# A change to a kernel

A Trainium2 kernel in raw Bass. Each change is traced through the code before it is run; then its result is given, and at the end why.

## The inputs

The reference program's inputs, by name, type and shape:

~~~text
x: float32 [16, 512, 128]
adj: float32 [512, 512]
L0_gnn_Wg0: float32 [128, 128]
L0_gnn_bg0: float32 [128]
L0_gnn_Wg1: float32 [128, 128]
L0_gnn_bg1: float32 [128]
L0_gnn_Wih: float32 [4, 512, 128]
L0_gnn_Whh: float32 [4, 512, 128]
L0_gnn_bih: float32 [4, 512]
L0_gnn_bhh: float32 [4, 512]
L1_gnn_alpha_train: float32 [512]
L1_gnn_w: float32 [128, 128]
L1_gnn_d: float32 [128]
L1_gnn_fc_in_w: float32 [128, 128]
L1_gnn_fc_in_b: float32 [128]
L2_gnn_W1: float32 [128, 128]
L2_gnn_b1: float32 [128]
L2_gnn_W2: float32 [128, 128]
L2_gnn_b2: float32 [128]
L3_gnn_W_lin: float32 [128, 128]
L3_gnn_W_val: float32 [128, 128]
L3_gnn_a: float32 [4, 32]
L3_gnn_W_out: float32 [128, 128]
L3_gnn_src: int32 [256]
L3_gnn_dst: int32 [256]
~~~

## The kernel

This version passes the check below. Parts that the changes do not touch are left out, as marked.

~~~python
from contextlib import ExitStack
import concourse.bass as bass
from concourse import mybir
F32 = mybir.dt.float32
I32 = mybir.dt.int32
ALU = mybir.AluOpType
ACT = mybir.ActivationFunctionType
AX = mybir.AxisListType
ds = bass.ds
P = 128
N = 512
C = N // P
B = 16
D = 128
TINY = 1e-30
HOUSE = N - 2
class Link:
    def __init__(self, eng, sem, lag=0):
        self.eng, self.sem, self.lag, self.n = eng, sem, lag, 0
    def __call__(self, ins):
        self.n += 1
        ins.then_inc(self.sem, 1)
        if self.n > self.lag:
            self.eng.wait_ge(self.sem, self.n - self.lag)
    def start(self, ins):
        self.n += 1
        ins.then_inc(self.sem, 1)
    def wait(self, back=0):
        self.eng.wait_ge(self.sem, self.n - back)
    def flush(self):
        self.eng.wait_ge(self.sem, self.n)
    def now(self, ins):
        self.n += 1
        ins.then_inc(self.sem, 1)
        self.flush()
    def restart(self):
        self.eng.sem_clear(self.sem)
        self.n = 0
def magnitude(dve, out, x):
    return dve.scalar_tensor_tensor(out=out, in0=x, scalar=-1.0, in1=x, op0=ALU.mult, op1=ALU.max)
def take(eng, sem, n=1):
    eng.wait_ge(sem, n)
    eng.sem_inc(sem, -n)
def allocators(nc, ctx):
    def sb(name, shape, dt=F32):
        return ctx.enter_context(nc.sbuf_tensor(name, shape, dt))
    def ps(name, shape, dt=F32):
        return ctx.enter_context(nc.psum_tensor(name, shape, dt))
    def sem(name):
        return ctx.enter_context(nc.semaphore(name))
    return sb, ps, sem
def laplacian(nc, k, adj, x, ins):
    with ExitStack() as ctx:
        sb, ps, sem = allocators(nc, ctx)
# ... lines 55 to 74 left out
            def get(to, name, view):
                sp.dma_start(to, view(ins[name])).then_inc(k.weights_loaded, 16)
# ... lines 77 to 96 left out
        def _(pool):
            link = Link(pool, pool_link)
            link(pool.memset(k.ones[:], 1.0))
            pool.affine_select(out=k.ident[:], in_=k.ones[:], compare_op=ALU.is_equal, fill=0.0, base=0,
                               pattern=[[-1, P]], channel_multiplier=1).then_inc(consts, 1)
            pool.iota(k.iota[:], pattern=[[1, N]], base=0, channel_multiplier=0,
                      allow_small_or_imprecise_dtypes=True).then_inc(consts, 1)
            pool.iota(k.node[:], pattern=[[P, C]], base=0, channel_multiplier=1,
                      allow_small_or_imprecise_dtypes=True).then_inc(consts, 1)
# ... lines 106 to 121 left out
        def _(act):
            act.wait_ge(deg_ready, 1)
            act.activation(sums[:, 5, :], sums[:, 4, :], ACT.Sqrt).then_inc(root_ready, 1)
# ... lines 125 to 165 left out
NB = 32
DELTA = 2.0 ** -50
def tridiagonal(nc, k):
    with ExitStack() as ctx:
        sb, ps, sem = allocators(nc, ctx)
        BF16 = mybir.dt.bfloat16
        PARTS = 3
        A = sb("A", [P, C, N])
# ... lines 174 to 176 left out
        first = sb("first", [P, C, N])
# ... lines 178 to 194 left out
        side = sb("side", [P, C])
# ... lines 196 to 236 left out
        pos = {}
        def window(c, start, steps):
            return vwv[:, c].rearrange("p j t -> p (j t)")[:, 8 + start:8 + start + 4 * steps]
        def norm_of(n):
            return totals[:, 2:4] if n >= 3 else change[:, 0, 0:2]
        @block.vector
        def _(dve):
            did = [0]
            def mark(ins, *name):
                did[0] += 1
                ins.then_inc(dve_did, 1)
                pos[name] = did[0]
            def after(*name):
                dve.wait_ge(dve_did, pos[name])
            def after_all():
                dve.wait_ge(dve_did, did[0])
# ... lines 253 to 277 left out
            def split(p, c0):
                if c0 == C - 1:
                    return
                o = c0 * P
                n_casts = sum(2 * (C - pc0) for pp, _, _, pc0 in panels if pp < p and pc0 < C - 1)
                for i, r in enumerate(range(c0, C)):
                    dve.wait_ge(cast_ready, n_casts + i + 1)
                    mark(dve.tensor_tensor(rest[:, r, o:N], A[:, r, o:N], parts[:, 0, r, o:N], ALU.subtract), "rest", p, r)
                for i, r in enumerate(range(c0, C)):
                    dve.wait_ge(cast_ready, n_casts + (C - c0) + i + 1)
                    mark(dve.tensor_tensor(parts[:, 2, r, o:N], rest[:, r, o:N], parts[:, 1, r, o:N], ALU.subtract),
                         "split", p)
            rows_made = [0]
            def step(j, row, c0, last):
# ... lines 292 to 300 left out
                w = vwv[:, c0:C, 2 + j, 1]
                def scaled(out, first_pair, count, by):
                    return dve.tensor_tensor(out.rearrange("p c (j t) -> p c j t", t=2),
                                             vwv[:, c0:C, 2 + first_pair:2 + first_pair + count, 0:2],
                                             by.rearrange("p (j t) -> p j t", t=2).unsqueeze(1).broadcast_to([P, n, count, 2]),
                                             ALU.mult)
                def pair_terms():
                    dve.wait_ge(coef_ready, row - row // NB)
                    mark(scaled(prod[:, c0:C, 0:2 * j], 0, j, coef[:, 0:2 * j]), "prod")
# ... lines 310 to 409 left out
            for p, base, steps, c0 in panels:
# ... lines 411 to 415 left out
                dve.wait_ge(turned_ready, p + 1)
                dve.wait_ge(half_ready, base + steps)
                dve.tensor_copy(vw_t[0:4 * steps, o:N], change[0:4 * steps, 0, o:N]).then_inc(sides_ready, 1)
                if c0 < C - 1:
                    dve.wait_ge(parts_ready, base + steps)
                after_all()
                dve.sem_clear(dve_did)
# ... lines 423 to 443 left out
        def _(pool):
# ... lines 445 to 450 left out
            for t, value in ((k.refl, 0.0), (k.tau, 0.0), (k.off, 0.0), (tiny, TINY * 1e-6)):
                pool.memset(t[:], value).then_inc(set_up, 1)
            for p, base, steps, c0 in panels:
                n = C - c0
                pool.wait_ge(opened, p + 1)
                link(pool.memset(x_rest[:], 0.0))
                for j in range(steps):
# ... lines 458 to 467 left out
                    pool.wait_ge(dve_did, pos["whole", row])
                    pool.tensor_tensor(side[:, c0:C], side[:, c0:C], whole, ALU.add).then_inc(side_ready, 1)
                    if n > 1:
                        pool.wait_ge(x0_ready, row + 1)
# ... lines 472 to 476 left out
        def _(pe):
            def norm(j, c0):
                n = C - c0
                if n >= 3:
                    pe.matmul(norm_of(n), k.ones[:], xx_sum[:], start=True, stop=True).then_inc(norm_ready, 1)
                    return
                for c in range(c0, C):
                    last = pe.matmul(norm_of(n), vwv[:, c, j % 2, 1:2].broadcast_to([P, P]), vwv[:, c, j % 2, 1:3],
                                     start=(c == c0), stop=(c == C - 1))
                last.then_inc(norm_ready, 1)
            def coefs(row, j):
                pe.wait_ge(newest_ready, row - row // NB)
                pe.wait_ge(dve_did, pos["on_pairs", row])
                used = 2 * j + 2 * min(j, 2)
                pe.matmul(coef[:, 0:used], k.ones[:], on_pairs_sum[:, 0:used], start=True, stop=True).then_inc(coef_ready, 1)
            def row_of(row, count):
                c = (row + 1) // P
                pe.matmul(row_e[:, 0:2 * count].rearrange("p (j t) -> p j t", t=2), first[:, c, row:row + 1].broadcast_to([P, P]),
                          vwv[:, c, 2:2 + count, 1:3], start=True, stop=True).then_inc(row_ready, 1)
            def products(c0, rows):
                for r in rows:
                    for c in range(c0, C):
                        for i in range(PARTS):
                            last = pe.matmul(product[:, r, 0:PARTS], parts[:, i, c, r * P:(r + 1) * P], x_parts[:, c, :],
                                             start=(c == c0 and i == 0), stop=(c == C - 1 and i == PARTS - 1))
                return last
            changed = 0
            pe.wait_ge(opened, 1)
            for p, base, steps, c0 in panels:
# ... lines 506 to 542 left out
                o = c0 * P
                pe.wait_ge(vt_ready, base + steps)
                pe.wait_ge(dve_did, pos["w", base + steps - 1])
                for i in range(2):
                    for c in range(c0, C):
# ... lines 548 to 555 left out
            for c in range(C):
                pe.matmul(change[:, 0, c * P:(c + 1) * P], k.ones[:], first[:, c, 0:P], start=True, stop=True)
            pe.matmul(change[:, 1, 0:P], k.ones[:], first[:, 0, P:2 * P], start=True, stop=True).then_inc(set_up, 1)
        @block.scalar
        def _(act):
            def casts(p, c0, where):
                if c0 == C - 1:
                    return
                o = c0 * P
                for r in range(c0, C):
                    if p:
                        act.wait_ge(dve_did, pos["changed", p, r])
                    act.copy(parts[:, 0, r, o:N], A[:, r, o:N]).then_inc(cast_ready, 1)
                for r in range(c0, C):
                    act.wait_ge(dve_did, pos["rest", p, r])
                    act.copy(parts[:, 1, r, o:N], rest[:, r, o:N]).then_inc(cast_ready, 1)
            act.wait_ge(set_up, 5)
            act.wait_ge(opened, 1)
            for p, base, steps, c0 in panels:
                n = C - c0
                casts(p, c0, None)
                for j in range(steps):
                    row = base + j
                    if j == 0:
# ... lines 580 to 583 left out
                    act.activation(root[:], norm_of(n)[:, 0:1], ACT.Sqrt, bias=tiny[:]).then_inc(root_ready, 1)
                    act.copy(vwv[:, c0:C, 1 - j % 2, 2], first[:, c0:C, row + 1]).then_inc(e_ready, 1)
                    act.wait_ge(dve_did, pos["tau", row])
                    act.activation(vwv[:, c0:C, 2 + j, 0:3:2], v[:, c0:C].unsqueeze(2).broadcast_to([P, n, 2]), ACT.Copy,
                                   scale=tau).then_inc(vt_ready, 1)
                    act.wait_ge(vt_ready, row + 1)
                    act.activation(vt_half[:, c0:C], vwv[:, c0:C, 2 + j, 0], ACT.Copy, scale=0.5).then_inc(half_ready, 1)
                    if j + 1 < steps:
                        act.wait_ge(dve_did, pos["ae_old" if j else "ae", row])
                        act.copy(prod_e[:, c0:C, 0], A[:, c0:C, row + 2]).then_inc(column_ready, 1)
                    if n > 1:
                        act.wait_ge(dve_did, pos["x", row + 1])
                        act.copy(x_parts[:, c0:C, 0], vwv[:, c0:C, 1 - j % 2, 1]).then_inc(x0_ready, 1)
                    if j + 1 < steps:
                        c, new = (row + 2) // P, min(j + 1, 2)
                        act.wait_ge(dve_did, pos["w", row])
                        act.activation(on_pairs_sum[:, 2 * j + 2:2 * j + 2 + 2 * new].rearrange("p (j t) -> p j t", t=2),
                                       vwv[:, c, 3 + j - new:3 + j, 1:3], ACT.Copy, scale=first[:, c, row + 1:row + 2])\
                            .then_inc(newest_ready, 1)
                act.wait_ge(turned_ready, p + 1)
                act.copy(wv_t[0:4 * steps, c0 * P:N], change[0:4 * steps, 1, c0 * P:N]).then_inc(sides_ready, 1)
                act.activation(k.off[:, base:base + steps], off_panel[:, 0:steps], ACT.Copy, scale=-1.0)
                act.copy(k.tau[:, base:base + steps], tau_panel[:, 0:steps])
                act.copy(k.refl[:, c0:C, base:base + steps], vwv[:, c0:C, 2:2 + steps, 0])
                act.wait_ge(opened, p + 2)
                act.drain().then_inc(panel_kept, 1)
ROUNDS = 3
CUTS = 15
BLOCK = 8
SPLITS = (N // 32, N // 16, N // 8, N // 4, N // 2)
WEIGHT_LOADS = 23
class Unit:
    def __init__(self, n, s, nb, nw, first, slot, t, gate0):
        self.n, self.s, self.nb, self.nw, self.first, self.slot, self.t, self.gate0 = n, s, nb, nw, first, slot, t, gate0
        self.size = nb * nw
        self.gates = [g for g in range(4) if t or g != 1]
        self.last = t == s - 1
def recurrent_units():
    units, gate = [], 0
    for s, nb in ((1, 1), (2, 2), (3, 2), (4, 4)):
        for i in range(B // nb // 2):
            for t in range(s):
                for slot in range(2):
                    u = Unit(len(units), s, nb, N // s, (2 * i + slot) * nb, slot, t, gate)
                    gate += len(u.gates)
                    units.append(u)
    return units
def eigenvalues_and_recurrence(nc, k):
    L = C * CUTS
    H = N // 2
    BLOCKS = (1 + ROUNDS) * H // BLOCK
    BF16 = mybir.dt.bfloat16
    EXPONENT, TOP = 0x7F800000, 0x7F000000
    BITS = 6
    with ExitStack() as ctx:
        sb, ps, sem = allocators(nc, ctx)
        rows = sb("rows2", [P, 2, H])
        off2 = sb("off2", [P, 2, H])
        span = sb("span", [P, N])
        bound = sb("bound", [P, 1])
        width = sb("width", [P, 1])
        steps = sb("steps", [P, CUTS])
        size2 = sb("size2", [P, 2, 2, L], I32)
        size = sb("size", [P, 2, L], I32)
        poly = sb("poly", [P, 2, 2, BLOCK + 2, L])
        sign = sb("signs", [P, 2, 2, BLOCK + 1, L], BF16)
        agree = sb("agree", [P, 2, BLOCK * L], BF16)
        identb = sb("identb", [P, P], BF16)
        zero = sb("zero", [P, BLOCK * L], BF16)
        count = sb("count", [P, L])
        need = sb("need", [P, C])
        need_row = sb("need_row", [P, N], BF16)
        half_count = sb("half_count", [P, L])
        one = sb("one_bf16", [P, 1], BF16)
        number = sb("number", [P, L])
        whole = sb("whole", [P, 1])
        passed = sb("passed", [P, BITS, N], BF16)
        meet = sb("meet", [P, 4, L])
        fewer = sb("fewer", [P, C, CUTS])
        moved = sb("moved", [P, C])
        wih_t = k.u[:].rearrange("p s (g d) -> p (s g) d", d=D)
        whh_t = k.u_t[:].rearrange("p s (g d) -> p (s g) d", d=D)
        wih = k.h[:, 0:4, :].rearrange("p s (g d) -> p (s g) d", d=D)
        whh = k.h[:, 4:8, :].rearrange("p s (g d) -> p (s g) d", d=D)
        square = k.h[:, 8, :].rearrange("p (i d) -> p i d", d=D)
        stack = k.h[0:36, 9, 0:P]
        spread, hidden = k.adj[:, 0:2, :], k.adj[:, 2:4, :]
        mixed, part = k.vec[:, 0:2, :], k.vec[:, 2:4, :]
        conv_bias = sb("gc_bias", [P, D])
        rowsum = sb("rowsum", [1, N])
        gate = sb("gate", [P, 2, 4, N])
        cell = sb("cell", [P, 2, N])
        squashed = sb("squashed", [P, 2, N])
        state = sb("state", [P, 2, N])
        total = ps("total", [P, N])
        both = ps("both_signs", [P, 2, N])
        lanes = ps("lanes", [P, N])
        ring = ps("gate_ps", [P, 4, N])
        cut = lanes[:, 0:L].rearrange("p (g j) -> p g j", j=CUTS)
        term = lanes[:, L:3 * L].rearrange("p (w l) -> p w l", w=2)
        all_passed = lanes[:, 3 * L:3 * L + C]
# ... lines 685 to 715 left out
        FUNCS = (ACT.Sigmoid, ACT.Sigmoid, ACT.Tanh, ACT.Sigmoid)
        COST_IH = {1: 0.9, 2: 1.2, 3: 1.2, 4: 1.5}
        shares = []
        def windows(u):
            return k.h[:, u.first:u.first + u.nb, u.t:u.t + u.s * (u.nw - 1) + 1:u.s]
        def written(u):
            before = [v.n for v in units if v.s == u.s - 1 and v.last and v.first < u.first + u.nb and u.first < v.first + v.nb]
            return max(before) + 1
        @block.tensor
        def _(pe):
# ... lines 726 to 752 left out
            def convolution():
                for i in range(B + 3):
# ... lines 755 to 762 left out
                    if 0 <= b < B:
# ... lines 764 to 768 left out
                        pe.matmul(ring[:, 1, :], k.w[:, 0, :], spread[:, b % 2, :], start=True, stop=False)
                        pe.matmul(ring[:, 1, :], k.rows[0:1, 0, :], rowsum[:], start=False, stop=True).then_inc(conv_ready[1], 1)
                        yield 1, 1.8
                    b = i - 2
# ... lines 773 to 810 left out
            def background():
                yield from weights()
                yield from convolution()
                yield from recurrence()
# ... lines 815 to 817 left out
            def rows_of(b, way, s):
                return sign[:, b, way, s:s + BLOCK, :].rearrange("p s l -> p (s l)")
# ... lines 820 to 853 left out
        def _(act):
# ... lines 855 to 900 left out
            def squash(u):
                act.wait_ge(cell_ready, u.n + 1)
                act.activation(squashed[:, u.slot, 0:u.size], cell[:, u.slot, 0:u.size], ACT.Tanh).then_inc(tanh_ready, 1)
            def recurrence():
                act.wait_ge(bias_added, 1)
                for u in units:
                    w = (u.s - 1) * 4
                    for p, g in enumerate(u.gates):
                        act.wait_ge(gates_ready, u.gate0 + p + 1)
                        if p == 0 and u.n >= 2:
                            act.wait_ge(state_ready, u.n - 1)
                        act.activation(gate[:, u.slot, g, 0:u.size], ring[:, (u.gate0 + p) % 4, 0:u.size], FUNCS[g],
                                       bias=k.gate_bias[:, w + g:w + g + 1]).then_inc(gates_read, 1)
                        if p == 0 and u.n:
                            squash(units[u.n - 1])
                        yield 1
                squash(units[-1])
            def background():
                yield from weights()
                yield from convolution()
                yield from recurrence()
            work = background()
            pieces = 0
            for j in range(BLOCKS):
                b = j % 2
                take(act, poly_full)
                take(act, sign_free)
                act.activation(sign[:, b], poly[:, b, :, 1:BLOCK + 2, :], ACT.Sign).then_inc(sign_full, 1)
                act.drain().then_inc(poly_free, 1)
                while j and pieces < shares[j - 1]:
                    pieces += next(work)
                take(act, both_full)
                take(act, agree_free)
                act.activation(agree[:], both[:, :, 0:BLOCK * L], ACT.Abs).then_inc(agree_full, 1)
            for n in work:
                pieces += n
        @block.gpsimd
        def _(pool):
            link = Link(pool, pool_link)
            pool.wait_ge(cols_ready, 1)
            pool.tensor_tensor(k.gate_bias[:], k.cols[:, 0:16], k.cols[:, 16:32], ALU.add).then_inc(bias_added, 1)
            pool.wait_ge(bias_ready, 2)
            for b in range(B):
                pool.wait_ge(conv_done[2], b + 1)
                here = mixed[:, b % 2, :].rearrange("p (c d) -> p c d", d=D)
                pool.tensor_tensor(here, here, conv_bias[:].unsqueeze(1).broadcast_to([P, C, D]), ALU.add).then_inc(mixed_ready, 1)
            def state_of(u):
                pool.wait_ge(tanh_ready, u.n + 1)
                og, th = gate[:, u.slot, 3, 0:u.size], squashed[:, u.slot, 0:u.size]
                if u.last:
                    pool.tensor_tensor(windows(u), og.rearrange("p (b w) -> p b w", w=u.nw),
                                       th.rearrange("p (b w) -> p b w", w=u.nw), ALU.mult).then_inc(state_ready, 1)
                else:
                    pool.tensor_tensor(state[:, u.slot, 0:u.size], og, th, ALU.mult).then_inc(state_ready, 1)
            for u in units:
                if u.n:
                    state_of(units[u.n - 1])
                ig, fg, gg, og = (gate[:, u.slot, g, 0:u.size] for g in range(4))
                c, ab = cell[:, u.slot, 0:u.size], part[:, u.slot, 0:u.size]
                pool.wait_ge(gates_read, u.gate0 + len(u.gates))
                if u.n >= 2:
# ... lines 962 to 970 left out
        def _(dve):
# ... lines 972 to 980 left out
            link(magnitude(dve, span[:], k.diag[:]))
            link(magnitude(dve, k.work[:], k.off[:]))
            link(dve.tensor_tensor(span[:], span[:], k.work[:], ALU.add))
            link(dve.tensor_tensor(span[:, 1:N], span[:, 1:N], k.work[:, 0:N - 1], ALU.add))
            link(dve.tensor_reduce(bound[:], span[:], AX.X, ALU.max))
            link(dve.tensor_scalar(bound[:], bound[:], TINY, None, ALU.add))
            link(dve.tensor_scalar(width[:], bound[:], 2.002 / (P * L + 1), None, ALU.mult))
            link(dve.memset(k.lam[:], 0.0))
            link(dve.tensor_scalar(bound[:], bound[:], -1.0007, None, ALU.mult))
            link(dve.tensor_scalar(k.lam[:], k.lam[:], bound[:], None, ALU.add))
            link(dve.tensor_scalar(need[:], k.node[:], -2.0, float(N), ALU.mult, ALU.add))
            link(dve.tensor_scalar(need_row[:], k.iota[:], -1.0, float(H), ALU.mult, ALU.add))
            link(dve.memset(one[:], 1.0))
            link(dve.tensor_scalar(whole[:], k.node[:, 0:1], float(L), None, ALU.mult))
            link(dve.tensor_scalar(number[:], k.iota[:, 1:L + 1], whole[:], None, ALU.add))
            link(dve.tensor_scalar(flat, number[:], width[:], bound[:], ALU.mult, ALU.add))
            dve.nop().then_inc(total_clear, 1)
            take(dve, poly_free)
            link.restart()
            pair = Link(dve, dve_link, lag=1)
            def sweep():
                link(dve.memset(poly[:, 0, :, 0, :], 0.0))
                link(dve.memset(poly[:, 0, :, 1, :], 1.0))
                link.restart()
                for i in range(H // BLOCK // 4):
                    for turn in range(4):
                        b = turn % 2
                        for s in range(BLOCK):
                            row = i * (4 * BLOCK) + (turn * BLOCK + s)
                            last = s == BLOCK - 1
                            for way in range(2):
                                pair(dve.scalar_tensor_tensor(out=term[:, way, :], in0=flat, scalar=rows[:, way, row:row + 1],
                                                              in1=poly[:, b, way, s + 1, :], op0=ALU.subtract, op1=ALU.mult))
                            if last:
                                pair(dve.tensor_scalar(size2[:], poly[:, b, :, s:s + 2, :].bitcast(I32), EXPONENT, None,
                                                       ALU.bitwise_and))
                            for way in range(2):
                                pair(dve.scalar_tensor_tensor(out=poly[:, b, way, s + 2, :], in0=poly[:, b, way, s, :],
                                                              scalar=off2[:, way, row:row + 1], in1=term[:, way, :],
                                                              op0=ALU.mult, op1=ALU.subtract))
                                if last and way == 0:
                                    pair(dve.tensor_tensor(size[:], size2[:, :, 0, :], size2[:, :, 1, :], ALU.max))
                                elif last:
                                    pair(dve.tensor_scalar(size[:], size[:], -1.0, float(TOP), ALU.mult, ALU.add))
                        pair.flush()
                        dve.nop().then_inc(poly_full, 1)
                        newest = poly[:, b, :, BLOCK:BLOCK + 2, :]
                        take(dve, poly_free)
                        pair.now(dve.tensor_tensor(poly[:, 1 - b, :, 0:2, :], newest,
                                                   size[:].bitcast(F32).unsqueeze(2).broadcast_to([P, 2, 2, L]), ALU.mult))
                    pair.restart()
                p0, p1, r0, r1 = (poly[:, 0, way, s, :] for way in range(2) for s in range(2))
                e = k.off[:, H - 1:H]
                m = [meet[:, j, :] for j in range(4)]
                link(dve.tensor_tensor(m[0], r1, p1, ALU.mult))
                link(dve.scalar_tensor_tensor(out=m[1], in0=r0, scalar=e, in1=p0, op0=ALU.mult, op1=ALU.mult))
                link(dve.tensor_scalar(m[1], m[1], e, None, ALU.mult))
                link(dve.tensor_tensor(m[0], m[0], m[1], ALU.subtract))
                for j, y in ((0, m[0]), (1, r0), (2, p1), (3, r1)):
                    link(dve.tensor_scalar(m[j], y, 0.0, 2.0, ALU.is_ge, ALU.mult))
                    link(dve.tensor_scalar(m[j], m[j], -1.0, None, ALU.add))
                link(dve.tensor_tensor(m[0], m[0], m[2], ALU.mult))
                link(dve.tensor_tensor(m[0], m[0], m[3], ALU.subtract))
                link(dve.tensor_tensor(m[0], m[0], m[1], ALU.mult))
                take(dve, total_ready)
                link(dve.tensor_reduce(count[:], total[:, 0:BLOCK * L].rearrange("p (s l) -> p l s", l=L), AX.X, ALU.add))
                dve.nop().then_inc(total_clear, 1)
                link(dve.scalar_tensor_tensor(out=count[:], in0=count[:], scalar=float(-N), in1=m[0],
                                              op0=ALU.add, op1=ALU.add))
            sweep()
            link(dve.tensor_scalar(half_count[:], count[:], 0.5, None, ALU.mult))
            link.restart()
            for l in range(L):
                if l >= BITS:
                    dve.wait_ge(passed_read, l - BITS + 1)
                dve.tensor_scalar(passed[:, l % BITS, :], need_row[:], half_count[:, l:l + 1], None, ALU.is_le)\
                    .then_inc(passed_ready, 1)
            dve.wait_ge(passed_read, L)
            pair.now(dve.scalar_tensor_tensor(out=k.lam[:], in0=all_passed, scalar=width[:], in1=k.lam[:],
                                              op0=ALU.mult, op1=ALU.add))
            pair.restart()
            with dve.Fori(0, ROUNDS) as _:
                link(dve.tensor_scalar(width[:], width[:], 1.0 / (CUTS + 1), None, ALU.mult))
                link(dve.tensor_scalar(steps[:], k.iota[:, 1:CUTS + 1], width[:], None, ALU.mult))
                link(dve.tensor_tensor(cut, steps[:].unsqueeze(1).broadcast_to([P, C, CUTS]),
                                       k.lam[:].unsqueeze(2).broadcast_to([P, C, CUTS]), ALU.add))
                link.restart()
                sweep()
                link(dve.tensor_tensor(fewer[:], count[:].rearrange("p (g j) -> p g j", g=C),
                                       need[:].unsqueeze(2).broadcast_to([P, C, CUTS]), ALU.is_ge))
                link(dve.tensor_reduce(moved[:], fewer[:], AX.X, ALU.add))
                link(dve.scalar_tensor_tensor(out=k.lam[:], in0=moved[:], scalar=width[:], in1=k.lam[:],
                                              op0=ALU.mult, op1=ALU.add))
                link.restart()
            link(dve.tensor_scalar(width[:], width[:], 0.5, None, ALU.mult))
            link(dve.tensor_scalar(k.lam[:], k.lam[:], width[:], None, ALU.add))
STEPS = 8
def diffusion_terms(nc, k):
    dt = 1.0 / STEPS
    from math import comb
    with ExitStack() as ctx:
        sb, ps, sem = allocators(nc, ctx)
        half = sb("half", [P, N])
        keep = sb("keep", [P, N])
        scaled = sb("scaled_w", [P, D])
        W = sb("W", [P, D])
        power = sb("power", [P, STEPS + 1, D])
        pi = sb("pi", [P, STEPS + 1, D])
        dcol = sb("dcol", [P, 1])
        S, q, M = k.S, k.M, k.M
        bank = ps("diff_ps", [P, 8, N])
# ... lines 1092 to 1097 left out
        def _(dve):
            link = Link(dve, dve_link)
            dve.wait_ge(sig, 1)
            link(dve.tensor_scalar(half[:], half[:], 0.5 * dt, None, ALU.mult))
            link(dve.tensor_tensor(S[:], k.adj_t[:], half[:].unsqueeze(1).broadcast_to([P, C, N]), ALU.mult))
            link(dve.tensor_scalar(keep[:], half[:], -1.0, 1.0 - dt, ALU.mult, ALU.add))
            for c in range(C):
                here = slice(c * P, (c + 1) * P)
                link(dve.tensor_tensor(keep[:, here], keep[:, here], k.ident[:], ALU.mult))
                link(dve.tensor_tensor(S[:, c, here], S[:, c, here], keep[:, here], ALU.add))
            link(dve.tensor_scalar(dcol[:], k.cols[:, 34:35], 0.0, 1.0, ALU.max, ALU.min))
            link(dve.tensor_scalar(scaled[:], k.sq_t[:, 0, :], dcol[:], dt, ALU.mult, ALU.mult))
            link(dve.tensor_copy(power[:, 0, :], k.ident[:]))
            ready.append(link.n)
# ... lines 1112 to 1133 left out
        def _(act):
            act.activation(half[:], k.alpha[:], ACT.Sigmoid).then_inc(sig, 1)
        @block.tensor
        def _(pe):
            pe.wait_ge(dve_link, ready[1])
            pe.matmul(bank[:, 0, 0:D], k.sq_t[:, 0, :], scaled[:], start=True, stop=True).then_inc(pe_done, 1)
            for j in range(2, STEPS + 1):
                pe.wait_ge(dve_link, ready[j])
                pe.matmul(bank[:, j % 2, 0:D], W[:], power[:, j - 1, :], start=True, stop=True).then_inc(pe_done, 1)
            pe.wait_ge(dve_link, ready[STEPS + 2])
            for i in range(STEPS + 1):
                pe.matmul(bank[:, 2 + i // 4, (i % 4) * D:(i % 4 + 1) * D], k.w[:, 4, :], pi[:, i, :], start=True, stop=True)
                last = pe.matmul(bank[0:1, 5 + i // 4, (i % 4) * D:(i % 4 + 1) * D], k.cols[:, 33:34], pi[:, i, :],
                                 start=True, stop=True)
            last.then_inc(pe_done, 1)
def vectors_and_diffusion(nc, k):
    with ExitStack() as ctx:
        sb, ps, sem = allocators(nc, ctx)
        S2, S3 = k.u_t, sb("S3", [P, C, N])
        moved = sb("moved_x", [P, 2, 4, N])
# ... lines 1154 to 1176 left out
        def _(pool):
            pool.wait_ge(top_ready, 1)
            pool.partition_all_reduce(one[:, 1:2], one[:, 0:1], P, bass.bass_isa.ReduceOp.max).then_inc(tops_ready, 1)
        ORDER = [("turn", c) for c in range(C)] + [("once", b) for b in range(4)]
        ORDER += [("square", c) for c in range(C)] + [("twice", b) for b in range(4)]
# ... lines 1182 to 1203 left out
        def held(q, g, c):
            return acc[:, c, :, :] if g == 1 else k.x[:, c, q * 4:q * 4 + 4, :]
        def turned(b, j):
            return moved[:, j - 1, b % 4, :] if j else k.h[:, b, :]
        @block.tensor
        def _(pe):
            for n, step in enumerate(ORDER):
# ... lines 1211 to 1213 left out
                if first > 0:
                    pe.wait_ge(free, first)
                if kind == "turn":
                    for c in range(C):
# ... lines 1218 to 1241 left out
                else:
                    q, g, nt = step
                    def ahead(c):
                        return pe.matmul(here, S3[:, c, nt * P:(nt + 1) * P],
                                         held(q, g + 1, c).rearrange("p b d -> p (b d)"), start=(c == 0),
                                         stop=(c == C - 1 and g == 1))
                    if g < 2:
                        pe.wait_ge(free, max(first, place[q, g + 1, 0] + 1))
                        ahead(0)
                    for b in range(4):
# ... lines 1252 to 1254 left out
                    if g < 2:
                        pe.wait_ge(free, max(place[q, g + 1, C - 1], place["bias", 0]) + 1)
                        for c in range(1, C):
                            last = ahead(c)
# ... lines 1259 to 1286 left out
        def _(dve):
# ... lines 1288 to 1342 left out
            link(dve.tensor_tensor(gam[:], k.vec[:], k.vec[:], ALU.mult))
            dve.tensor_reduce(norm[:], gam[:], AX.X, ALU.add).then_inc(norm_ready, 1)
            dve.tensor_copy(one[:, 0:1], k.lam[:, C - 1:C]).then_inc(top_ready, 1)
            dve.wait_ge(root_ready, 1)
            link(dve.reciprocal(norm[:], root[:]))
# ... lines 1348 to 1351 left out
            def join(m, c):
                link(dve.tensor_scalar(se, k.off[:, m - 1:m], 0.0, 2.0, ALU.is_ge, ALU.mult))
                link(dve.tensor_scalar(se, se, -1.0, None, ALU.add))
                link(dve.tensor_tensor(ae, se, k.off[:, m - 1:m], ALU.mult))
                link(dve.tensor_tensor(a, k.vec[:, :, m - 1], norm[:], ALU.mult))
                link(dve.tensor_tensor(b, k.vec[:, :, m], norm[:], ALU.mult))
                link(dve.tensor_scalar(b, b, se, None, ALU.mult))
                link(dve.tensor_tensor(c, a, b, ALU.add))
                link(dve.tensor_tensor(d, a, b, ALU.subtract))
            def signs(out, x, factor=1.0):
                link(dve.tensor_scalar(out, x, 0.0, 2.0 * factor, ALU.is_ge, ALU.mult))
                link(dve.tensor_scalar(out, out, -factor, None, ALU.add))
# ... lines 1364 to 1397 left out
def back_transform(nc, k):
    LEVELS = 7
    with ExitStack() as ctx:
        sb, ps, sem = allocators(nc, ctx)
# ... lines 1402 to 1407 left out
        scaled = sb("scaled", [P, N])
# ... lines 1409 to 1416 left out
        ALL = [(c, b) for c in range(C) for b in range(B)]
        @block.scalar
        def _(act):
            for first in range(0, C * B, 4):
                norm.sums(act, ALL[first:first + 4])
            norm.act_root(act)
            norm.act_tiles(act, ALL)
        @block.gpsimd
        def _(pool):
            pool.affine_select(out=upper[:], in_=k.ones[:], compare_op=ALU.is_gt, fill=0.0, base=0,
                               pattern=[[1, P]], channel_multiplier=-1).then_inc(consts, 1)
# ... lines 1428 to 1430 left out
            def mine(last):
                turn[0] += 1
                last.then_inc(pe_done, 1)
                pe.wait_ge(dve_done, turn[0])
# ... lines 1435 to 1475 left out
            def theirs():
                turn[0] += 1
                dve.wait_ge(pe_done, turn[0])
            def done():
                dve.drain().then_inc(dve_done, 1)
# ... lines 1481 to 1527 left out
        _, ps, sem = allocators(nc, ctx)
# ... lines 1529 to 1533 left out
        def _(pe):
            for b in range(B):
                if b >= 4:
                    pe.wait_ge(used, b - 3)
                for c in range(C):
                    last = pe.transpose(bank[:, b % 4, c * P:(c + 1) * P], k.h[:, b, c * P:(c + 1) * P], k.ident[:])
                last.then_inc(ready, 1)
        @block.vector
        def _(dve):
            for b in range(B):
                dve.wait_ge(ready, b + 1)
                xb = k.x[:, :, b, :]
                dve.tensor_tensor(xb, xb, bank[:, b % 4, :].rearrange("p (c d) -> p c d", d=D), ALU.add)\
                    .then_inc(used, 1)
def layer_norm(nc, k, tag, out=None):
    R = C * B
    with ExitStack() as ctx:
        sb, _, sem = allocators(nc, ctx)
# ... lines 1552 to 1563 left out
        def _(act):
            for c in range(C):
                act.wait_ge(centred, c + 1)
                act.activation(sq[:, c], k.x[:, c], ACT.Square).then_inc(squared, 1)
            act.wait_ge(var_ready, 1)
            act.activation(root[:], var[:], ACT.Sqrt).then_inc(root_ready, 1)
        @block.vector
        def _(dve):
            link = Link(dve, dve_link)
            per = lambda t, c: t[:, c * B:(c + 1) * B]
            for c in range(C):
                link(dve.tensor_reduce(per(mean, c), k.x[:, c], AX.X, ALU.add))
                link(dve.tensor_scalar(per(mean, c), per(mean, c), 1.0 / D, None, ALU.mult))
                dve.tensor_tensor(k.x[:, c], k.x[:, c], per(mean, c).unsqueeze(2).broadcast_to([P, B, D]),
                                  ALU.subtract).then_inc(centred, 1)
            for c in range(C):
                dve.wait_ge(squared, c + 1)
# ... lines 1581 to 1588 left out
        def _(sp):
            if out is not None:
                for c in range(C):
                    sp.wait_ge(dve_link, 3 * C + 2 + c)
                    sp.dma_start(out[:, c * P:(c + 1) * P, :].rearrange("b p d -> p b d"), k.x[:, c]).then_inc(stored, 16)
                sp.wait_ge(stored, 16 * C)
class Moments:
    def __init__(self, nc, ctx, k, tag):
        sb, _, sem = allocators(nc, ctx)
# ... lines 1598 to 1610 left out
        self.link = sem("norm_link" + tag)
        self.n = 0
    def sums(self, act, tiles):
# ... lines 1614 to 1617 left out
        first = self.n
        if first:
            act.wait_ge(self.squared, first)
        for j, (c, b) in enumerate(tiles):
            i = c * B + b
            act.wait_ge(self.summed, first + j + 1)
            act.activation(self.junk[:, 4 + j, :], self.k.x[:, c, b, :], ACT.Square, bias=self.neg_mean[:, i:i + 1],
                           accum_out=self.squares[:, i:i + 1]).then_inc(self.squared, 1)
        self.n += len(tiles)
    def act_root(self, act):
        act.wait_ge(self.var_ready, 1)
        act.activation(self.root[:], self.squares[:], ACT.Sqrt).then_inc(self.root_ready, 1)
    def dve_scale(self, dve):
        dve.wait_ge(self.squared, C * B)
        dve.tensor_scalar(self.squares[:], self.squares[:], 1.0 / D, 1e-5, ALU.mult, ALU.add).then_inc(self.var_ready, 1)
        dve.wait_ge(self.root_ready, 1)
        dve.reciprocal(self.root[:], self.root[:]).then_inc(self.link, 1)
        dve.wait_ge(self.link, 1)
        dve.tensor_tensor(self.shift[:], self.neg_mean[:], self.root[:], ALU.mult).then_inc(self.scale_ready, 1)
    def act_tiles(self, act, tiles):
        act.wait_ge(self.scale_ready, 1)
        for c, b in tiles:
            i = c * B + b
            to = self.k.x[:, c, b, :]
            act.activation(to, to, ACT.Identity, bias=self.shift[:, i:i + 1], scale=self.root[:, i:i + 1])\
                .then_inc(self.act_done, 1)
    def dve_tiles(self, dve, tiles):
        for c, b in tiles:
            i = c * B + b
            to = self.k.x[:, c, b, :]
            dve.tensor_scalar(to, to, self.neg_mean[:, i:i + 1], self.root[:, i:i + 1], ALU.add, ALU.mult)\
                .then_inc(self.dve_done, 1)
DVE_TILES = [(c, b) for c in range(C) for b in range(10)]
ACT_TILES = [(c, b) for c in range(C) for b in range(10, B)]
def turn_x(nc, k):
    with ExitStack() as ctx:
        _, ps, sem = allocators(nc, ctx)
# ... lines 1655 to 1660 left out
        def _(pe):
            for b in range(B):
                if b >= 4:
                    pe.wait_ge((used_dve, used_act)[b % 2], (b - 4) // 2 + 1)
                for c in range(C):
                    last = pe.transpose(bank[:, b % 4, c * P:(c + 1) * P], k.x[:, c, b, :], k.ident[:])
                last.then_inc(ready, 1)
        @block.vector
        def _(dve):
            for b in range(0, B, 2):
                dve.wait_ge(ready, b + 1)
                dve.tensor_copy(k.h[:, b, :], bank[:, b % 4, :]).then_inc(used_dve, 1)
        @block.scalar
        def _(act):
            for b in range(1, B, 2):
                act.wait_ge(ready, b + 1)
                act.copy(k.h[:, b, :], bank[:, b % 4, :]).then_inc(used_act, 1)
E = 256
HEADS = 4
EC = E // P
DH = D // HEADS
def spectral(nc, k):
    with ExitStack() as ctx:
        sb, ps, sem = allocators(nc, ctx)
# ... lines 1685 to 1751 left out
        def _(pool):
            pool.memset(a_cols[:], 0.0).then_inc(pool_done, 1)
        @block.vector
        def _(dve):
# ... lines 1756 to 1759 left out
            for i in range(B + 2):
# ... lines 1761 to 1766 left out
                if 0 <= b:
                    dve.wait_ge(ready[2], b + 1)
                    dve.tensor_tensor(res[:, :, b, :], bank[2][:, b % 2, :].rearrange("p (c d) -> p c d", d=D),
                                      bias[:].unsqueeze(1).broadcast_to([P, C, D]), ALU.add).then_inc(done[2], 1)
            for j in range(16):
                g, nt = j // C, j % C
# ... lines 1773 to 1828 left out
        sb, ps, sem = allocators(nc, ctx)
# ... lines 1830 to 1833 left out
        pair = sb("pair", [P, 2, 2, E])
# ... lines 1835 to 1854 left out
        def _(sp):
            for c in range(C):
                sp.wait_ge(norm.dve_done, (c + 1) * len(DVE_TILES) // C)
                sp.wait_ge(norm.act_done, (c + 1) * len(ACT_TILES) // C)
                sp.dma_start(out[:, c * P:(c + 1) * P, :].rearrange("b p d -> p b d"), k.x[:, c]).then_inc(stored, 16)
            sp.wait_ge(stored, 16 * C)
# ... lines 1861 to 1863 left out
            def theirs():
                turn[0] += 1
                pe.wait_ge(dve_done, turn[0])
            def mine(last):
                last.then_inc(pe_done, 1)
# ... lines 1869 to 1940 left out
        def _(act):
            act.wait_ge(to_act, 1)
            act.activation(log_row[:], tmp[:, 0, :], ACT.Ln).then_inc(act_done, 1)
            act.wait_ge(to_act, 2)
            act.activation(score[:], top[:], ACT.Exp).then_inc(act_done, 1)
            for b in range(B):
                act.wait_ge(added, b + 1)
                norm.sums(act, [(c, b) for c in range(C)])
            norm.act_root(act)
            norm.act_tiles(act, ACT_TILES)
# ... lines 1951 to 1954 left out
            def theirs():
                turn[0] += 1
                dve.wait_ge(pe_done, turn[0])
            def mine():
                dve.drain().then_inc(dve_done, 1)
# ... lines 1960 to 2031 left out
        sb, _, sem = allocators(nc, ctx)
# ... lines 2033 to 2035 left out
        k.iota = sb("iota", [P, N])
# ... lines 2037 to 2060 left out
            k.work = sb("work", [P, N])
            k.lam = sb("lam", [P, C])
# ... lines 2063 to 2076 left out
        sb, _, _ = allocators(nc, ctx)
# ... lines 2078 to 2087 left out
def kernel(**inputs):
# ... lines 2089 to 2094 left out
    for name in inputs:
        a = _np.ascontiguousarray(inputs[name])
        arrays[name + "_dram"] = a
        ins[name] = nc.dram_tensor(name + "_dram", a.shape, _mybir.dt.from_np(a.dtype), kind="ExternalInput").ap()
    out = nc.dram_tensor("out_dram", (16, 512, 128), _mybir.dt.float32, kind="ExternalOutput").ap()
# ... lines 2100 to 2103 left out
~~~

## The check

Each version is built for the chip and then run in the instruction-level simulator with its race detector on. The run must end, and the outputs must be finite and agree with the reference within bounds. A version can fail by a data race, a semaphore race, a deadlock, NaN or inf, wrong values, a read of memory that it has not written, or a refusal by the build. The simulator fills memory that was never written with NaN and refuses most reads of bytes that still belong to an earlier tile.

## Change 1, to the kernel above

~~~diff
--- before.py
+++ after.py
@@ -607,7 +607,7 @@
                 act.copy(k.refl[:, c0:C, base:base + steps], vwv[:, c0:C, 2:2 + steps, 0])
                 act.wait_ge(opened, p + 2)
                 act.drain().then_inc(panel_kept, 1)
-ROUNDS = 3
+ROUNDS = 2
 CUTS = 15
 BLOCK = 8
 SPLITS = (N // 32, N // 16, N // 8, N // 4, N // 2)
@@ -633,7 +633,7 @@
     H = N // 2
     BLOCKS = (1 + ROUNDS) * H // BLOCK
     BF16 = mybir.dt.bfloat16
-    EXPONENT, TOP = 0x7F800000, 0x7F000000
+    EXPONENT, TOP, ONE = 0x7F800000, 0x7F000000, 0x3F800000
     BITS = 6
     with ExitStack() as ctx:
         sb, ps, sem = allocators(nc, ctx)
@@ -661,6 +661,14 @@
         meet = sb("meet", [P, 4, L])
         fewer = sb("fewer", [P, C, CUTS])
         moved = sb("moved", [P, C])
+        scales = sb("scales", [P, 2, L])
+        value = sb("value", [P, L])
+        chosen = sb("chosen", [P, C, CUTS])
+        picked = sb("picked", [P, C, CUTS])
+        ends = sb("ends", [P, 4, C])
+        factor = sb("factor", [P, 2, C], I32)
+        nearest = sb("nearest", [P, C])
+        share = sb("share", [P, 3, C])
         wih_t = k.u[:].rearrange("p s (g d) -> p (s g) d", d=D)
         whh_t = k.u_t[:].rearrange("p s (g d) -> p (s g) d", d=D)
         wih = k.h[:, 0:4, :].rearrange("p s (g d) -> p (s g) d", d=D)
@@ -932,6 +940,8 @@
                 take(act, both_full)
                 take(act, agree_free)
                 act.activation(agree[:], both[:, :, 0:BLOCK * L], ACT.Abs).then_inc(agree_full, 1)
+                while j % (H // BLOCK) == H // BLOCK - 1 and pieces < shares[j]:
+                    pieces += next(work)
             for n in work:
                 pieces += n
         @block.gpsimd
@@ -998,9 +1008,11 @@
             take(dve, poly_free)
             link.restart()
             pair = Link(dve, dve_link, lag=1)
-            def sweep():
+            def sweep(scaled=False):
                 link(dve.memset(poly[:, 0, :, 0, :], 0.0))
                 link(dve.memset(poly[:, 0, :, 1, :], 1.0))
+                if scaled:
+                    link(dve.memset(scales[:], 0.0))
                 link.restart()
                 for i in range(H // BLOCK // 4):
                     for turn in range(4):
@@ -1026,6 +1038,8 @@
                         dve.nop().then_inc(poly_full, 1)
                         newest = poly[:, b, :, BLOCK:BLOCK + 2, :]
                         take(dve, poly_free)
+                        if scaled:
+                            pair.start(dve.tensor_tensor(scales[:], scales[:], size[:], ALU.add))
                         pair.now(dve.tensor_tensor(poly[:, 1 - b, :, 0:2, :], newest,
                                                    size[:].bitcast(F32).unsqueeze(2).broadcast_to([P, 2, 2, L]), ALU.mult))
                     pair.restart()
@@ -1036,6 +1050,8 @@
                 link(dve.scalar_tensor_tensor(out=m[1], in0=r0, scalar=e, in1=p0, op0=ALU.mult, op1=ALU.mult))
                 link(dve.tensor_scalar(m[1], m[1], e, None, ALU.mult))
                 link(dve.tensor_tensor(m[0], m[0], m[1], ALU.subtract))
+                if scaled:
+                    link(dve.tensor_copy(value[:], m[0]))
                 for j, y in ((0, m[0]), (1, r0), (2, p1), (3, r1)):
                     link(dve.tensor_scalar(m[j], y, 0.0, 2.0, ALU.is_ge, ALU.mult))
                     link(dve.tensor_scalar(m[j], m[j], -1.0, None, ALU.add))
@@ -1059,21 +1075,51 @@
             pair.now(dve.scalar_tensor_tensor(out=k.lam[:], in0=all_passed, scalar=width[:], in1=k.lam[:],
                                               op0=ALU.mult, op1=ALU.add))
             pair.restart()
-            with dve.Fori(0, ROUNDS) as _:
-                link(dve.tensor_scalar(width[:], width[:], 1.0 / (CUTS + 1), None, ALU.mult))
-                link(dve.tensor_scalar(steps[:], k.iota[:, 1:CUTS + 1], width[:], None, ALU.mult))
+            def refine(first, pieces):
+                link(dve.tensor_scalar(width[:], width[:], 1.0 / pieces, None, ALU.mult))
+                link(dve.tensor_scalar(steps[:], k.iota[:, first:first + CUTS], width[:], None, ALU.mult))
                 link(dve.tensor_tensor(cut, steps[:].unsqueeze(1).broadcast_to([P, C, CUTS]),
                                        k.lam[:].unsqueeze(2).broadcast_to([P, C, CUTS]), ALU.add))
                 link.restart()
-                sweep()
+                sweep(scaled=(first == 0))
                 link(dve.tensor_tensor(fewer[:], count[:].rearrange("p (g j) -> p g j", g=C),
                                        need[:].unsqueeze(2).broadcast_to([P, C, CUTS]), ALU.is_ge))
                 link(dve.tensor_reduce(moved[:], fewer[:], AX.X, ALU.add))
+            for _ in range(ROUNDS - 1):
+                refine(1, CUTS + 1)
                 link(dve.scalar_tensor_tensor(out=k.lam[:], in0=moved[:], scalar=width[:], in1=k.lam[:],
                                               op0=ALU.mult, op1=ALU.add))
-                link.restart()
-            link(dve.tensor_scalar(width[:], width[:], 0.5, None, ALU.mult))
-            link(dve.tensor_scalar(k.lam[:], k.lam[:], width[:], None, ALU.add))
+            refine(0, CUTS - 1)
+            whole_scale = fewer[:].rearrange("p g j -> p (g j)")
+            link(dve.tensor_tensor(whole_scale, scales[:, 0, :], scales[:, 1, :], ALU.add))
+            link(dve.tensor_scalar(moved[:], moved[:], 1.0, float(CUTS - 1), ALU.max, ALU.min))
+            link(dve.tensor_tensor(chosen[:], k.iota[:, 1:CUTS + 1].unsqueeze(1).broadcast_to([P, C, CUTS]),
+                                   moved[:].unsqueeze(2).broadcast_to([P, C, CUTS]), ALU.is_equal))
+            at_cuts = value[:].rearrange("p (g j) -> p g j", g=C)
+            for i, of in enumerate((at_cuts, fewer[:])):
+                for side in range(2):
+                    link(dve.tensor_tensor(picked[:, :, 0:CUTS - 1], of[:, :, side:side + CUTS - 1], chosen[:, :, 0:CUTS - 1],
+                                           ALU.mult))
+                    link(dve.tensor_reduce(ends[:, 2 * i + side, :], picked[:, :, 0:CUTS - 1], AX.X, ALU.add))
+            link(dve.tensor_tensor(nearest[:], ends[:, 2, :], ends[:, 3, :], ALU.min))
+            link(dve.tensor_tensor(ends[:, 2:4, :], nearest[:].unsqueeze(1).broadcast_to([P, 2, C]), ends[:, 2:4, :],
+                                   ALU.subtract))
+            link(dve.tensor_scalar(factor[:], ends[:, 2:4, :], float(ONE), 0.0, ALU.add, ALU.max))
+            link(dve.tensor_tensor(ends[:, 0:2, :], ends[:, 0:2, :], factor[:].bitcast(F32), ALU.mult))
+            good, gap, part_way = (share[:, i, :] for i in range(3))
+            link(dve.tensor_scalar(ends[:, 2:4, :], ends[:, 0:2, :], 0.0, None, ALU.is_ge))
+            link(dve.tensor_tensor(good, ends[:, 2, :], ends[:, 3, :], ALU.not_equal))
+            link(dve.tensor_tensor(gap, ends[:, 0, :], ends[:, 1, :], ALU.subtract))
+            link(dve.tensor_tensor(gap, gap, good, ALU.mult))
+            link(dve.tensor_tensor(ends[:, 2, :], ends[:, 2, :], ends[:, 3, :], ALU.is_equal))
+            link(dve.tensor_tensor(gap, gap, ends[:, 2, :], ALU.add))
+            link(dve.reciprocal(part_way, gap))
+            link(dve.tensor_tensor(part_way, part_way, ends[:, 0, :], ALU.mult))
+            link(dve.tensor_scalar(part_way, part_way, 0.5, None, ALU.subtract))
+            link(dve.tensor_tensor(part_way, part_way, good, ALU.mult))
+            link(dve.scalar_tensor_tensor(out=moved[:], in0=part_way, scalar=-0.5, in1=moved[:], op0=ALU.add, op1=ALU.add))
+            link(dve.scalar_tensor_tensor(out=k.lam[:], in0=moved[:], scalar=width[:], in1=k.lam[:],
+                                          op0=ALU.mult, op1=ALU.add))
 STEPS = 8
 def diffusion_terms(nc, k):
     dt = 1.0 / STEPS
~~~

### Trace

1. Hunks, in order.
 - `ROUNDS` goes from 3 to 2, so `BLOCKS = (1 + ROUNDS) * H // BLOCK` goes from 128 to 96.
 - `ONE = 0x3F800000` is added.
 - Eight SBUF tensors are added: `scales`, `value`, `chosen`, `picked`, `ends`, `factor` (I32), `nearest`, `share`.
 - ScalarE gets a second `while` on `shares[j]` after `agree` at the last block of each sweep.
 - `sweep(scaled)` gains a memset of `scales`, an add of `size` before each rescale (semaphore `dve_link`), and a copy of `m[0]` into `value`.
 - The `Fori` becomes Python calls of `refine`, and a secant step replaces the final half width.

2. Block counts. The sweeps are the first one, `refine(1, 16)` once (`range(ROUNDS - 1)` is `range(1)`), and `refine(0, 14)`. That is 3 sweeps of `H // BLOCK` = 256/8 = 32 blocks, or 96, equal to `BLOCKS`. Each sweep runs `range(8)` times 4 turns = 32 `poly_full` increments, so ScalarE's 96 takes are all met.

3. Space. With C=4, L=60, CUTS=15 the new bytes per partition are 480+240+240+240+64+32+16+48 = 1360. The total cannot be formed because other allocations are left out, and the growth is small. Whether these names clash with names in left-out lines cannot be seen; in the printed lines none of the eight strings recurs.

4. ScalarE's new loop. Does `shares[j]` at j = 31, 63, 95 make ScalarE wait for something TensorE cannot reach? The appends to `shares` are in left-out lines of the TensorE block, so index 95 cannot be confirmed there. The printed position is after `.then_inc(agree_full, 1)`, so ScalarE has already given block j everything it owes. The pieces wait on `gates_ready` and `state_ready`, fed by TensorE and GpSimd.
 Without the loop, at a sweep's end, VectorE waits in `take(dve, total_ready)`. If TensorE were stuck in a piece needing `gates_read`, ScalarE would be stuck in `take(act, poly_full)` for the next sweep. With fewer blocks, pieces per block may exceed the four slots of `ring`. The new loop removes that edge, since ScalarE reads those gates before it asks for `poly_full`.
 TensorE could also be inside the `passed` phase at j = 31, where it exchanges `passed_ready` and `passed_read` with VectorE only; neither printed wait is on ScalarE. `pieces` is monotone, so the next block's `pieces < shares[j - 1]` is simply false, and `for n in work` still drains the rest. No cycle is visible.

5. `link` and `pair` on one semaphore. Both use `dve_link`, so their counts must be zero when the other starts. In `sweep` the memsets go through `link`, each waited for, and then `link.restart()` clears. One group of four turns now makes 4·(32+3+2) = 148 increments in the scaled sweep, 144 otherwise.
 The added line is `pair.start(dve.tensor_tensor(scales...))`: if n was 35 after `pair.flush()`, it becomes 36 with no wait. Then `pair.now` makes it 37 and waits for 37. That value needs both increments, so both are complete. At the fourth turn `pair.restart()` clears after this same wait. The clear is ordered.

6. Data hazards around `scales`. The add reads `size`, whose last writer is the way-1 `tensor_scalar`; `pair.flush()` waits for it. The rescale beside it only reads `size` and writes `poly`, disjoint from `scales`. The next write of `size` is a block later, after `pair.now` has waited. The next add to `scales` is likewise after it. The first add follows the linked memset. The Trainium skill warns that same-engine read-after-write needs a semaphore; every pair here has one.

7. `link` across `refine`. After a sweep `pair.restart()` leaves semaphore 0, and `link.n` is 0 from the restart inside `sweep`. The tail counts up from there. After `refine(1, 16)` there is no restart, but `refine(0, 14)` continues at the same n, and its restart before `sweep` comes after a waited instruction. With the loop unrolled in Python, `link.n` and the hardware count stay equal. The old `Fori` needed the restart for its back edge; this code does not.

8. `value`. `link(dve.tensor_copy(value[:], m[0]))` stands after the linked subtract and before the `is_ge` on `m[0]`. It therefore holds r1·p1 − e²·r0·p0, the determinant up to the scale. It is written only in the scaled sweep, and read only after it.

9. Are the scale sums exact? `size` is TOP minus an exponent field, a multiple of 2^23 up to 254·2^23. The add takes int32 as in1 and fp32 as in0 and out; VectorE computes in fp32 and converts operands. After 32 blocks the sum is at most 8128·2^23, and both ways 16256·2^23, 14 significant bits, so exact.
 `whole_scale` overwrites `fewer`, whose reduction into `moved` was waited for. Flattened "p (g j)" matches `scales[:, 0, :]` with l = g·15+j.

10. `factor`. `ends[:, 2:4]` becomes nearest − s, at most 0. Adding 127·2^23 and taking max with 0 gives a non-negative multiple of 2^23, exact in int32. Seen as fp32 it is 2^(difference), or 0.0 when too small. Since `size` multiplies by 2^(127−E), a larger sum means a smaller true value, so the direction is right. The `bitcast(F32)` read follows the linked write.

11. Indexing of the secant. Cuts lie at lam + 0..14 times width/14. `moved` is clamped to 1..14; `chosen` is one where iota value 1..15 equals it, index moved−1 in 0..13. `of[:, :, 0:14]` picks cut moved−1 and `of[:, :, 1:15]` picks cut moved. For moved=14, sides are cuts 13 and 14, in range. The result is moved − 0.5 + (left/(left−right) − 0.5), that is moved − 1 + the fraction: the zero between these cuts. Without a sign change it is the midpoint.

12. Division. Can the reciprocal meet zero? With equal signs `good` is 0, gap becomes 0 and then 1. With opposite signs, left ≥ 0 and right < 0 or the reverse, so gap is non-zero; a negative value rounded to −0 counts as ≥ 0 and drops to the midpoint case. At least one factor is 1.0, so gap is not driven to the subnormals by scaling alone. A subnormal gap would need a near-zero determinant at the unscaled cut, which is improbable. The masked product is finite times 0.

13. Accuracy. The first sweep leaves 2.002·bound/7681; division by 16 and 14 leaves about 1.2e-6 of the bound, against 6.4e-8 before. Within so short an interval the determinant is almost linear for an isolated eigenvalue, so the secant recovers about fp32 rounding. Two eigenvalues in one interval give no sign change and an error near 6e-7 of the bound, still small.

14. Operand rules. The new secant tensors are all SBUF, at most two tensor inputs each, starting at partition 0, broadcasts by step 0 on inputs only. `refine` still writes `cut` in PSUM as fp32, as a 4-byte word.

15. Weighing. The riskiest new access is the unwaited add into `scales`, closed by the following `pair.now`, whose count covers it. The remaining doubt is the left-out TensorE scheduling of `shares` and the spread of eigenvalues. The forecast is that the version passes.

Verdict before the run: it passes the check (chance of passing: 77 in 100).

### Result

The version passed the check. It also gave the right result on a Trainium2 chip.

## Why change 1 passed

A near version produced NaN or inf:

~~~text
NonfiniteError: share has 16 nonfinite elements, 3.125%
~~~

From that version to this one:

~~~diff
--- before.py
+++ after.py
@@ -1112,6 +1112,6 @@
             link(dve.tensor_tensor(gap, ends[:, 0, :], ends[:, 1, :], ALU.subtract))
             link(dve.tensor_tensor(gap, gap, good, ALU.mult))
-            link(dve.tensor_tensor(gap, gap, good, ALU.subtract))
-            link(dve.tensor_scalar(gap, gap, 1.0, None, ALU.add))
+            link(dve.tensor_tensor(ends[:, 2, :], ends[:, 2, :], ends[:, 3, :], ALU.is_equal))
+            link(dve.tensor_tensor(gap, gap, ends[:, 2, :], ALU.add))
             link(dve.reciprocal(part_way, gap))
             link(dve.tensor_tensor(part_way, part_way, ends[:, 0, :], ALU.mult))
~~~

The easiest place to break was the divisor of `dve.reciprocal(part_way, gap)`. The passing lines keep it non-zero. `good` is 1 where the two `is_ge` flags differ. `ends[:, 2, :]` then becomes their `is_equal`, which is 0 exactly where `good` is 1. So `gap` times `good` plus that flag is the gap unchanged where the signs differ, and 1 where they agree. `good` is computed before `ends[:, 2, :]` is overwritten, and each instruction passes through `link`.

The near version formed `(gap * good - good) + 1.0` instead. That equals the gap only on paper. In fp32, the engine's compute precision by the Trainium skill, subtracting 1 from a gap of at most 2^-25 in size gives -1, and adding 1 gives 0. The reciprocal is then infinite.

The message fits: `share` has 16 nonfinite elements, and 3.125% makes 512 elements, the P times C = 128 times 4 of one slice of `share`. That the slice is `part_way`, right after the reciprocal, is likely, since the message names only the tensor. Only the gap lines differ between the versions, so the deciding rule comes from the code together with fp32 rounding. The chip run reported for the passing version is right.

The trace in hindsight. The forecast was right. Step 12 decided it: it put the gap at 1 for equal signs and non-zero for opposite signs, though it did not say that adding an exact 0 matters and that subtracting and re-adding 1 would lose a small gap. The recounted figures hold: 96 blocks, 1360 bytes, 148 against 144 increments, 1.2e-6 against 6.4e-8. Step 4 rested on left-out TensorE lines, and its reason for the new ScalarE loop was a guess; the pass shows that no deadlock arose, not that this was the loop's reason. Step 13's accuracy and step 3's space were estimates that the pass settles for this test.

To carry over. When a masked divisor replaces bad entries with 1, check that good entries get exactly 0 added; subtracting and re-adding 1 in fp32 turns a tiny divisor into 0.
